# Relational graph attention layer with edge softmax, projection and two layer norms

A Trainium2 kernel in Tile, and a series of changes to it. Each change is traced through the code, then its result is given.

The printed `windowed_path` handles 100000 edges as 196 groups of 512, taken in 66 steps of three groups, the last two steps having two. For each step GpSimd gathers key and value rows into one of six `kvs_` buffers, TensorE spreads the query rows into `qe`, and VectorE forms logits that TensorE turns into `lt`. VectorE scans for the segment maximum, ScalarE takes the exponentials, and `weights` and `weigh` build `wv`, which `sums` adds into `both` through the placement tile `at`. Finished windows go through `norm`, `relations` and `by_node` into `oT`; finished blocks of 128 nodes are projected and pass through two layer norms. Tile orders conflicting accesses by dependencies and by the slots of each tag, and `windowed_path` stands inside `tc.manual_schedule()`, so each engine also keeps the written order. After the loop a hand-ordered tail closes steps 63, 64 and 65, with `room` lending the three PSUM banks of `qe` to other uses.

## The inputs

The reference program's inputs, by name, type and shape:

~~~text
x: float32 [3125, 128]
src: int32 [100000]
dst: int32 [100000]
edge_type_5: int32 [100000]
L0_gnn_W_Q: float32 [5, 8, 128, 16]
L0_gnn_W_K: float32 [5, 8, 128, 16]
L0_gnn_W_V: float32 [5, 8, 128, 16]
L0_gnn_attn_bias: float32 [5, 8]
L0_gnn_out_proj_w: float32 [128, 128]
L0_gnn_out_proj_b: float32 [128]
L0_gnn_ln_gamma: float32 [128]
L0_gnn_ln_beta: float32 [128]
~~~

## The kernel

This version passes the check below. Parts that the changes do not touch are left out, as marked.

~~~python
from contextlib import ExitStack
import concourse.bass as bass
import concourse.tile as tile
from concourse import mybir
from concourse._compat import with_exitstack
from concourse.masks import make_identity
F32 = mybir.dt.float32
BF16 = mybir.dt.bfloat16
I32 = mybir.dt.int32
AF = mybir.ActivationFunctionType
ALU = mybir.AluOpType
AX = mybir.AxisListType
PSUM = bass.MemoryType.PSUM
DRAM = bass.MemoryType.DRAM
P = 128
N = 3125
NT = 25
NP = NT * P
R = 5
HEADS = 8
HD = 16
H = 128
E = 100000
C = 782
EP = P * C
NROW = R * NP
QW = H + HEADS
KVW = 2 * H
SW = H + 2 * HEADS
J = 34
NG = C // J
LN_EPS = 1e-5
BIG = 1e30
NEG4 = -4e9
GE = 512
T = GE // P
NGR = -(-E // GE)
HG = 99
HR = NGR - HG
G3 = 3
STEPS = [G3] * ((NGR - 4) // G3) + [2, 2]
NST = len(STEPS)
G0 = [sum(STEPS[:k]) for k in range(NST + 1)]
AT = [(k, i) for k in range(NST) for i in range(STEPS[k])]
WN = 25
WR = WN * R
RH = 3
QN = 8
QR = QN * R
NTILE = -(-E // P)
LANES = R * HEADS
L3 = G3 * LANES
SEG = 64
WIDE = GE + 2 * SEG
MW = WIDE + 1
PADS = GE - SEG - (E - (NGR - 1) * GE) + (2 * HG - NGR) * (GE - SEG)
PW = H + HEADS
FAR = 4000
AHEAD = 3
KVB = 6
KVA = 3
SHUT = -(2.0 ** 126)
# ... lines 63 to 79 left out
):
    nc = tc.nc
    flag = ctx.enter_context(tc.tile_pool(name="flag", bufs=1))
    n_bad_i = flag.tile([1, 1], I32, name="n_bad_i")
# ... lines 84 to 94 left out
def slack(b):
    n = min(P * b, N)
    e = E * n / N
    return int(5.0 * max(e * (1 - e / E), 0.0) ** 0.5) + 16 if 0 < n < N else 0
def full_at(b):
    last = P * E // N * (b + 1) + slack(b + 1)
    return -(-min(E, last) // GE) - 1 if b < NT - 1 else NGR - 1
def tiles_of(g):
    return -(-min(GE, E - g * GE) // P)
def block_of(g):
    return min(
        b for b in range(NT)
        if b == NT - 1 or P * E // N * (b + 1) - slack(b + 1) >= min(E, (g + 1) * GE)
    )
def windowed_path(
    tc, n_bad_i, x, src, dst, edge_type, w_q, w_k, w_v, attn_bias, out_w, out_b, gamma, beta, out
):
    nc = tc.nc
    ctx = ExitStack()
    const = ctx.enter_context(tc.tile_pool(name="const", bufs=1))
    dram = ctx.enter_context(tc.tile_pool(name="dram", bufs=1, space=DRAM))
    kv_d = dram.tile([((NT - 1) * P + 64) * R, KVW], F32, name="kv_d")
    q_d = dram.tile([NP * R * 3, H], BF16, name="q_d")
    key_d = dram.tile([NGR, GE], BF16, name="key_d")
    msk_d = dram.tile([NGR, MW], BF16, name="msk_d")
    def keep(name, shape, dt=F32):
        return const.tile(shape, dt, name=name)
# ... lines 122 to 134 left out
    def kv_tile(i):
        pool = ctx.enter_context(tc.tile_pool(name=f"kvp{i}", bufs=1))
        return pool.tile([P, T * G3, KVW], F32, name=f"kv{i}")
    early = [kv_tile(i) for i in range(KVA)]
    pre = ExitStack()
    load = pre.enter_context(tc.tile_pool(name="load", bufs=1))
    pps = pre.enter_context(tc.tile_pool(name="pps", bufs=1, space=PSUM))
    work = pre.enter_context(tc.tile_pool(name="work", bufs=2))
# ... lines 143 to 147 left out
    fr = load.tile([1, NGR * T], I32, name="fr")
    nc.vector.memset(fr[:, NTILE:], 0)
    wn = load.tile([2 * R * HEADS, H * HD], F32, name="wn")
    wnq = load.tile([R * HEADS, H * HD], F32, name="wnq")
    def load_x(c0, c1):
        nc.sync.dma_start(
            xn[:, c0:c1, :], x[c0 * P : c1 * P].rearrange("(i p) h -> p i h", p=P)
        )
# ... lines 156 to 170 left out
    def load_rows(name, a, pad):
        t = load.tile([HG, 2, GE], I32, name=name)
        nc.vector.memset(t[:, 1, :], pad)
        nc.sync.dma_start(t[:, 0, :], a[: HG * GE].rearrange("(g i) -> g i", i=GE))
        nc.sync.dma_start(
            t[: HR - 1, 1, :], a[HG * GE : (NGR - 1) * GE].rearrange("(g i) -> g i", i=GE)
        )
        rest = E - (NGR - 1) * GE
        nc.gpsimd.dma_start(
            t[HR - 1 : HR, 1, :rest], a[(NGR - 1) * GE :].rearrange("(g i) -> g i", g=1)
        )
        return t
    mid = SEG + 1
    dst_w = load.tile([HG, 2, mid + GE + SEG], I32, name="dst_w")
    nc.vector.memset(dst_w[:, 1, :], FAR)
    nc.vector.memset(dst_w[:, 0, :mid], -1)
    def rows_of(first, n):
        return bass.AP(
            tensor=dst.tensor, offset=dst.offset + first * GE - mid, ap=[[GE, n], [1, mid + GE + SEG]]
        )
# ... lines 191 to 207 left out
    lr = load.tile([1, NGR], I32, name="lr")
# ... lines 209 to 214 left out
    base = load.tile([HG, 2], I32, name="base")
    def iota(name, pattern, n, base=0, mult=0, dt=F32, pool=const):
        t = pool.tile([P, n], dt, name=name)
        nc.gpsimd.iota(
            t, pattern=pattern, base=base, channel_multiplier=mult,
            allow_small_or_imprecise_dtypes=True,
        )
        return t
# ... lines 223 to 236 left out
    lo = load.tile([1, NGR], F32, name="lo")
    hi = load.tile([1, NGR], F32, name="hi")
# ... lines 239 to 246 left out
    def turn(b):
        tp = pps.tile([P, P], F32, name="tp", tag="tr", bufs=2)
        nc.tensor.transpose(tp, xn[:, b, :], ident)
        xT = work.tile([P, P], F32, name="xT", bufs=6)
        (nc.scalar.copy if b in (1, 3) else nc.vector.tensor_copy)(xT, tp)
        return xT
    xT = {b: turn(b) for b in range(4)}
    wkv = load.tile([P, R, 2, H], F32, name="wkv")
    kv_to = wkv.rearrange("h r s (k d) -> h s r k d", d=HD)
    q_to = wq.rearrange("h r (k d) -> h r k d", d=HD)
    for n, d0 in enumerate(range(0, HD, 4)):
        wp = pps.tile([P, 4, 2, R, HEADS], F32, name="wp", tag="pr", bufs=4)
# ... lines 259 to 267 left out
    def query_weights(d0):
        wp = pps.tile([P, 8, R, HEADS], F32, name="wpq", tag="wp", bufs=2)
        for d in range(8):
            nc.tensor.transpose(
                wp[:, d].rearrange("h r k -> h (r k)"), wnq[:, d0 + d :: HD],
                ident[: R * HEADS, : R * HEADS],
            )
        nc.scalar.copy(q_to[:, :, :, d0 : d0 + 8], wp.rearrange("h d r k -> h r k d"))
    frf = load.tile([1, NGR], F32, name="frf")
    gap = load.tile([P, NGR], F32, name="gap")
    def begins():
        nc.vector.tensor_copy(frf, fr[:, ::T])
        nc.vector.tensor_copy(first, fr[:, ::T])
        nc.vector.tensor_scalar_mul(first15, fr, float(R * 3))
        fp = pps.tile([P, NGR], F32, name="fp", tag="tr", bufs=2)
        nc.tensor.matmul(fp, ones[0:1, :], frf, start=True, stop=True)
        firsts = load.tile([P, NGR], F32, name="firsts")
        nc.vector.tensor_copy(firsts, fp)
        nc.vector.memset(gap[:, 0:1], 0.0)
        nc.vector.tensor_tensor(
            gap[:, 1:], firsts[:, 1:], firsts[:, : NGR - 1], op=ALU.subtract
        )
    def spills():
        nc.vector.scalar_tensor_tensor(
            gap[:, 1:], gap[:, 1:], float(R), nkey[:, T - 1, : NGR - 1],
            op0=ALU.mult, op1=ALU.add,
        )
        nc.vector.tensor_tensor(
            over,
            gap[:, :, None].to_broadcast([P, NGR, R]),
            nrel[:, None, :].to_broadcast([P, NGR, R]),
            op=ALU.is_equal,
        )
    row_in = keep("row_in", [P, 1])
    gather_heads = keep("gather_heads", [P, G3, HEADS])
    def lanes():
        third = load.tile([P, 2], I32, name="third")
# ... lines 305 to 317 left out
    def table(b, xT):
        n_ = P if b < NT - 1 else 64
        kvs = work.tile([P, R * 2, H], F32, name="kvs", bufs=3)
        wf = wkv.rearrange("h r s c -> h (r s) c")
        for n, (c0, c1) in enumerate(((0, 4), (4, 8), (8, 10))):
            pr = pps.tile([P, 4, H], F32, name="pr", tag="pr", bufs=4)
# ... lines 324 to 334 left out
    kvrow = load.tile([HG, 2, GE], F32, name="kvrow")
    keyr = load.tile([HG, 2, GE], F32, name="keyr")
    near = load.tile([HG, 2, T], F32, name="near")
    typr = load.tile([HG, 2, GE], F32, name="typr")
    def keys_a():
        nc.vector.tensor_copy(base, dst_r[:, :, 0])
        basef = load.tile([HG, 2], F32, name="basef")
        nc.vector.tensor_copy(basef, base)
        for s in range(2):
            nc.vector.tensor_scalar(
                keyr[:, s, :], dst_r[:, s, :], basef[:, s : s + 1], float(R),
                op0=ALU.subtract, op1=ALU.mult,
            )
        nc.vector.tensor_copy(near, keyr[:, :, ::P])
    def to_rows(rows, t):
        nc.scalar.dma_start(rows[:HG, :], t[:, 0])
        for p0, p1 in ((0, HR - 1), (HR - 1, HR)):
            nc.scalar.dma_start(rows[HG + p0 : HG + p1, :], t[p0:p1, 1])
    def keys_b():
        nc.vector.tensor_tensor(keyr, keyr, typ_r, op=ALU.add)
        keyb = load.tile([HG, 2, GE], BF16, name="keyb")
        nc.vector.tensor_tensor(
            keyb.rearrange("g s (t i) -> g (s t) i", i=P),
            keyr.rearrange("g s (t i) -> g (s t) i", i=P),
            near.rearrange("g s t -> g (s t)")[:, :, None].to_broadcast([HG, 2 * T, P]),
            op=ALU.subtract,
        )
        to_rows(key_d, keyb)
    def keys_c():
        nc.vector.scalar_tensor_tensor(
            kvrow.rearrange("g s i -> g (s i)"), src_r.rearrange("g s i -> g (s i)"), float(R),
            typ_r.rearrange("g s i -> g (s i)"), op0=ALU.mult, op1=ALU.add,
        )
        nc.scalar.copy(typr, typ_r)
    msk = load.tile([HG, 2, MW], BF16, name="msk")
    def masks_a():
        nc.vector.memset(msk[:, :, WIDE:], -BIG)
        nc.vector.tensor_tensor(
            msk[:, :, :WIDE], dst_w[:, :, :WIDE], dst_w[:, :, 1 : WIDE + 1], op=ALU.not_equal
        )
    def masks_b():
        nc.vector.tensor_scalar_mul(msk[:, :, :WIDE], msk[:, :, :WIDE], -BIG)
        to_rows(msk_d, msk)
    def along(a, s, put):
        ep = pps.tile([P, T, HG], F32, name="ep", tag="wp", bufs=2)
        for t in range(T):
            nc.tensor.transpose(ep[:, t, :], a[:, s, t * P : (t + 1) * P], ident[:HG, :HG])
        n = HR if s else HG
        put(ep[:, :, :n], slice(s * HG, s * HG + n), n)
    def put_idx(ep, g, n):
        nc.vector.tensor_copy(idx[:, :, g], ep)
    def put_key(ep, g, n):
        nc.scalar.mul(nkey[:, :, g], ep, -1.0)
    def turn_types(s):
        ep = pps.tile([P, T, HG], F32, name="ep", tag="wp", bufs=2)
        for t in range(T):
            nc.tensor.transpose(ep[:, t, :], typr[:, s, t * P : (t + 1) * P], ident[:HG, :HG])
        return ep
# ... lines 393 to 404 left out
    def sorted_rows():
        srt = load.tile([HG, 2, GE], BF16, name="srt")
        nc.vector.tensor_tensor(
            srt[:, :, : GE - 1], dst_r[:, :, : GE - 1], dst_r[:, :, 1:], op=ALU.is_gt
        )
        nc.vector.tensor_reduce(vio[:HG, 0:1], srt[:, :, : GE - 1], AX.XY, ALU.add)
    def short_rows():
        lng = load.tile([HG, 2, GE - SEG], BF16, name="lng")
        nc.vector.tensor_tensor(
            lng, dst_r[:, :, : GE - SEG], dst_r[:, :, SEG:], op=ALU.is_equal
        )
        nc.vector.tensor_reduce(vio[:HG, 1:2], lng, AX.XY, ALU.add)
    def sorted_ends():
        lrf = load.tile([1, 2, NGR], F32, name="lrf")
# ... lines 419 to 432 left out
    def short_tiles():
        spans = load.tile([HG, 2, T], F32, name="spans")
# ... lines 435 to 441 left out
        last = load.tile([1, 1], F32, name="last")
# ... lines 443 to 448 left out
    def checks():
        vp = pps.tile([P, 8], F32, name="vp", tag="tr", bufs=2)
        nc.tensor.matmul(vp, ones, vio, start=True, stop=True)
        nc.vector.tensor_reduce(vio[:, 0:1], vp, AX.X, ALU.add)
        nc.vector.tensor_scalar_add(n_bad_i, vio[0:1, 0:1], -float(PADS + 1))
    typ_ep = {}
    def types(s, rs):
        def run():
            if s not in typ_ep:
                typ_ep[s] = turn_types(s)
            for r in rs:
                put_typ(typ_ep[s], s, r)
        return run
# ... lines 462 to 491 left out
    def store_rows(b, q3):
        nc.sync.dma_start(
            q_d[b * P * R * 3 : (b + 1) * P * R * 3, :].rearrange("(p c) h -> p (c h)", c=3 * R),
            q3.rearrange("p r s h -> p (r s h)"),
        )
    first_q = 4
    tps, xts, prs = [], [], []
    for b in range(first_q):
        tp = pps.tile([P, P], F32, name="tp", tag="tr", bufs=2)
        nc.tensor.transpose(tp, xn[:, b, :], ident)
        xt = work.tile([P, P], F32, name="xT", bufs=6)
        nc.scalar.copy(xt, tp)
        q3 = work.tile([P, R, 3, H], BF16, name="q3", bufs=3)
        for c0, c1 in ((0, RH), (RH, R)):
            n_ = c1 - c0
            pr = pps.tile([P, 4, H], F32, name="pr", tag="pr", bufs=4)
            nc.tensor.matmul(pr[:, :n_], xt, wq[:, c0:c1, :], start=True, stop=True)
            nc.scalar.copy(q3[:, c0:c1, 0, :], pr[:, :n_])
            rem = work.tile([P, RH, H], F32, name="rem", bufs=2)
# ... lines 511 to 525 left out
    ow = load.tile([P, H], F32, name="ow")
# ... lines 527 to 534 left out
    op_ = pps.tile([P, P], F32, name="op_", tag="tr", bufs=2)
# ... lines 536 to 538 left out
    ps = ctx.enter_context(tc.tile_pool(name="ps", bufs=1, space=PSUM))
    kvs_ = early + [kv_tile(i) for i in range(KVA, KVB)]
    flow = ctx.enter_context(tc.tile_pool(name="flow", bufs=2))
    live = {}
    def groups(k):
        return range(G0[k], G0[k + 1]) if 0 <= k < NST else ()
    def starts(table, a, b, engine):
        _, at = nc.values_load_multi_w_load_instructions(
            table[0:1, a:b],
            engines=[engine],
            min_val=0,
            max_val=(N - 1) * (R * 3 if table is first15 else 1),
            skip_runtime_bounds_check_because="destinations are nodes",
        )
        return at
    SPE, ACTE = mybir.EngineType.SP, mybir.EngineType.Activation
    def gather(k):
        kv, n = kvs_[k % KVB], len(groups(k))
        for i, g in enumerate(groups(k)):
            for t in range(tiles_of(g)):
                nc.gpsimd.indirect_dma_start(
                    out=kv[:, t * n + i, :], out_offset=None, in_=kv_d[:, :],
                    in_offset=bass.IndirectOffsetOnAxis(ap=idx[:, t, g : g + 1], axis=0),
                )
    def turn_q(b):
        tp = ps.tile([P, P], F32, name="tp", tag="fin")
        nc.tensor.transpose(tp, xn[:, b, :], ident)
        live["tp", b] = tp
    def turned(b):
        live["xT", b] = xT = flow.tile([P, P], F32, name="xTq", bufs=1)
        nc.scalar.copy(xT, live.pop(("tp", b)))
    def queries(b, c0, c1):
        if c0 == 0:
            live["q3", b] = flow.tile([P, R, 3, H], BF16, name="q3", bufs=1)
        pr = ps.tile([P, c1 - c0, H], F32, name="prq", tag="fin")
        nc.tensor.matmul(pr, live["xT", b], wq[:, c0:c1, :], start=True, stop=True)
        live["pr", b, c0] = pr, live["q3", b][:, c0:c1], c1 - c0
    def first_part(b, c0):
        pr, q3, n = live["pr", b, c0]
        nc.scalar.copy(q3[:, :, 0, :], pr)
    def remainder(b, c0):
        pr, q3, n = live.pop(("pr", b, c0))
        nc.vector.tensor_tensor(pr, pr, q3[:, :, 0, :], op=ALU.subtract)
        live["rem", b, c0] = pr, q3
    def second_part(b, c0):
        rem, q3 = live["rem", b, c0]
        nc.scalar.copy(q3[:, :, 1, :], rem)
    def third_part(b, c0):
        rem, q3 = live.pop(("rem", b, c0))
        nc.vector.tensor_tensor(q3[:, :, 2, :], rem, q3[:, :, 1, :], op=ALU.subtract)
    def store_q(b):
        live.pop(("xT", b))
        store_rows(b, live.pop(("q3", b)))
    def fetch(k):
        gs = groups(k)
        n = len(gs)
        kt = flow.tile([3 * QR, G3, GE], BF16, name="kt", bufs=2)
        nc.sync.dma_start(
# ... lines 597 to 599 left out
        qw = flow.tile([3 * QR, T * G3, H], BF16, name="qw", bufs=3)
# ... lines 601 to 604 left out
    def fetch_masks(k):
        n = len(groups(k))
        live["mk", k] = mk = flow.tile([L3, MW], BF16, name="mk", bufs=3)
        rows = msk_d[G0[k] : G0[k] + n]
        nc.sync.dma_start(
            mk[: n * LANES, :],
            bass.AP(tensor=rows.tensor, offset=rows.offset, ap=[[MW, n], [0, LANES], [1, MW]]),
        )
    def spot(k):
        n = len(groups(k))
        hot = flow.tile([3 * QR, G3, GE], BF16, name="hot", bufs=2)
        nc.vector.tensor_scalar(
            hot[:, :n], live.pop(("kt", k))[:, :n], row_in[: 3 * QR], None, op0=ALU.is_equal
        )
        live["hot", k] = hot
    def spread_q(k):
        hot, qw, n = live.pop(("hot", k)), live.pop(("qw", k)), len(groups(k))
        live["qe", k] = qe = ps.tile([P, T * G3, H], F32, name="qe")
        for i in range(n):
            for t in range(T):
                nc.tensor.matmul(
                    qe[:, t * n + i, :], hot[:, i, t * P : (t + 1) * P], qw[:, t * n + i, :],
                    start=True, stop=True,
                )
    def heads(a):
        return a.rearrange("p g (k d) -> p g k d", d=HD)
    def products(k):
        n = T * len(groups(k))
        kv, qe = kvs_[k % KVB], live.pop(("qe", k))
        live["prod", k] = prod = flow.tile([P, T * G3, H], F32, name="prod", bufs=1)
        nc.vector.tensor_tensor(prod[:, :n], kv[:, :n, :H], qe[:, :n], op=ALU.mult)
    def lanes_of(k):
        if ("lx", k) not in live:
            live["lx", k] = flow.tile([P, T * (G3 + 1), R, HEADS], F32, name="lx", bufs=3)
        return live["lx", k]
    def near(a, k, p, i):
        q = slice(p, p + SEG)
        nc.vector.tensor_tensor(
            a,
            live["lg", k][q, i : i + 1, :].to_broadcast([SEG, R, HEADS]),
            shut[q, k, :, i : i + 1].to_broadcast([SEG, R, HEADS]),
            op=ALU.add,
        )
    def logits(k, lg=None):
        n = len(groups(k))
        if lg is None:
            lg = ps.tile([P, T * G3 * HEADS], F32, name="lg", tag="small")
        lg = live["lg", k] = lg[:, : T * n * HEADS].rearrange("p (t k) -> p t k", k=HEADS)
        nc.vector.tensor_reduce(lg, heads(live.pop(("prod", k))[:, : T * n]), AX.X, ALU.add)
        if k:
            near(lanes_of(k - 1)[:SEG, len(groups(k - 1)) + 1], k, 0, 0)
        else:
            nc.vector.memset(lanes_of(0)[P - SEG :, (T - 1) * (G3 + 1)], 0.0)
        lx = lanes_of(k)
        nc.vector.tensor_tensor(
            lx.rearrange("p (t j) r k -> p t j r k", t=T)[:, :, 1 : n + 1],
            lg[:, :, None, :].to_broadcast([P, T * n, R, HEADS]).rearrange(
                "p (t i) r k -> p t i r k", t=T
            ),
            shut[:, k, :, : T * n].rearrange("p r n -> p n r")[:, :, :, None].to_broadcast(
                [P, T * n, R, HEADS]
            ).rearrange("p (t i) r k -> p t i r k", t=T),
            op=ALU.add,
        )
        del live["lg", k]
    def pass_on(k):
        n = len(groups(k))
        if k + 1 < NST:
            nc.scalar.copy(
                lanes_of(k + 1)[P - SEG :, (T - 1) * (G3 + 1)],
                live["lx", k][P - SEG :, (T - 1) * (G3 + 1) + n],
            )
        else:
            nc.vector.memset(live["lx", k][:SEG, n + 1], 0.0)
    def turned_lanes(k, c, p, w, j):
        n = len(groups(k))
        nc.tensor.transpose(
            live["lt", k][: n * LANES, c : c + w],
            live["lx", k][p : p + w, j : j + n].rearrange("p g r k -> p (g r k)"),
            ident[p : p + w, p : p + w],
        )
    def turn_logits(k, room=None):
        live["lt", k] = ps.tile([L3, 4 * GE // 2], F32, name="lt") if room is None else room
        for t in range(T):
            turned_lanes(k, 2 * SEG + t * P, 0, P, t * (G3 + 1) + 1)
        turned_lanes(k, SEG, P - SEG, SEG, (T - 1) * (G3 + 1))
    def turn_next(k):
        turned_lanes(k, 2 * SEG + GE, 0, SEG, 2)
        del live["lx", k]
    def keep_logits(k):
        n = len(groups(k)) * LANES
        ls = flow.tile([L3, GE], F32, name="ls", bufs=3)
        nc.scalar.copy(ls[:n], live["lt", k][:n, 2 * SEG : 2 * SEG + GE])
        live["ls", k] = ls
    def scans(k):
        n = len(groups(k)) * LANES
        mk, lt = live.pop(("mk", k)), live["lt", k][:n, SEG : SEG + WIDE]
        nc.vector.tensor_tensor_scan(
            lt, mk[:n, :WIDE], lt, -BIG, op0=ALU.add, op1=ALU.max
        )
        nc.vector.tensor_tensor_scan(
            lt[:, ::-1], mk[:n, WIDE:0:-1], lt[:, ::-1], -BIG, op0=ALU.add, op1=ALU.max
        )
    def less_max(k):
        n = len(groups(k)) * LANES
        lt, ls = live.pop(("lt", k)), live["ls", k]
        nc.vector.scalar_tensor_tensor(
            ls[:n], lt[:n, 2 * SEG : 2 * SEG + GE], floor[:n], ls[:n],
            op0=ALU.max, op1=ALU.subtract,
        )
    def exps(k):
        n = len(groups(k)) * LANES
        ls = live["ls", k]
        nc.scalar.activation(ls[:n], ls[:n], AF.Exp, scale=-0.25)
    def turn_exps(k, tag="small"):
        n = len(groups(k))
        ls = live.pop(("ls", k))
        ex = ps.tile([P, T * G3, HEADS], F32, name="ex", tag=tag)[:, : T * n]
        for t in range(T):
            nc.tensor.matmul(
                ex[:, t * n : (t + 1) * n], ls[: n * LANES, t * P : (t + 1) * P],
                gather_heads[: n * LANES, :n], start=True, stop=True,
            )
        live["ex", k] = ex
    def weights(k, wv=None):
        n = T * len(groups(k))
        if wv is None:
            wv = flow.tile([P, T * G3, PW], F32, name="wv")
        nc.scalar.copy(wv[:, :n, H:], live["ex", k])
        live["wv", k] = wv
    def weigh(k):
        n = T * len(groups(k))
        wv, kv, ex = live["wv", k], kvs_[k % KVB], live.pop(("ex", k))
        nc.vector.tensor_tensor(
            heads(wv[:, :n, :H]), heads(kv[:, :n, H:]),
            ex[:, :, :, None].to_broadcast([P, n, HEADS, HD]), op=ALU.mult,
        )
    def places(g):
        at = flow.tile([P, T, WR], F32, name="at", bufs=5)
        n = tiles_of(g)
        for t in range(n):
            nc.scalar.activation(
                at[:, t, :], row_at[:, :WR], AF.Abs, bias=nkey[:, t, g : g + 1], scale=1.0
            )
        nc.scalar.activation(at[:, :n], at[:, :n], AF.Relu, bias=1.0, scale=-1.0)
        live["at", g] = at
    def sums(g):
        k, i = AT[g]
        n = len(groups(k))
        if i == 0 and ("both", k) not in live:
            live["both", k] = ps.tile([P, G3 * (PW + HEADS)], F32, name="both")
        pp = total(k)[:, i]
        at, wv = live.pop(("at", g)), live["wv", k]
        end = tiles_of(g) - 1
        for t in range(end + 1):
            if g and t == end:
                last, j = AT[g - 1]
                nc.tensor.matmul(
                    pp[:R], over[:, g, :],
                    live["wv", last][:, (T - 1) * len(groups(last)) + j, :],
                    start=False, stop=False,
                )
            nc.tensor.matmul(
                pp[:WR], at[:, t, :], wv[:, t * n + i, :], start=(t == 0), stop=(t == end)
            )
        if i == 0:
            live.pop(("wv", k - 1), None)
    def total(k):
        return live["both", k][:, : G3 * PW].rearrange("p (g c) -> p g c", g=G3)
    def norm(k):
        n, pp = len(groups(k)), total(k)
        tot = live["both", k][:, G3 * PW :].rearrange("p (g c) -> p g c", g=G3)[:WR, :n]
        nc.vector.tensor_scalar_add(tot, pp[:WR, :n, H:PW], 1e-12)
        den = flow.tile([WR, G3, HEADS], F32, name="den", bufs=1)[:, :n]
        nc.vector.reciprocal(den, tot)
        o5 = flow.tile([WR, G3, H], F32, name="o5")
        nc.vector.tensor_tensor(
            o5[:, :n].rearrange("p g (k d) -> p g k d", d=HD),
            pp[:WR, :n, :H].rearrange("p g (k d) -> p g k d", d=HD),
            den[:, :, :, None].to_broadcast([WR, n, HEADS, HD]),
            op=ALU.mult,
        )
        live["o5", k] = o5
        live.pop(("both", k))
    def relations(k):
        o5 = live.pop(("o5", k))
        live["nodes", k] = nodes = ps.tile([P, G3, WN], F32, name="nodes", tag="fin")
        for i, g in enumerate(groups(k)):
            nc.tensor.matmul(nodes[:, i], o5[:, i], rsum[:WR], start=True, stop=True)
    def by_node(k):
        for i, f in enumerate(starts(first, G0[k], G0[k + 1], ACTE)):
            nc.scalar.copy(oT[:, bass.ds(f, WN)], live["nodes", k][:, i])
    def project(b, tag="fin"):
        n = min(P, N - b * P)
        pj = ps.tile([P, H], F32, name="pj", tag=tag)
        nc.tensor.matmul(pj[:n], oT[:, b * P : b * P + n], out_wT, start=True, stop=False)
        nc.tensor.matmul(pj[:n], ones[0:1, :n], lift, start=False, stop=True)
        live["pj", b] = pj
    def pair():
        return flow.tile([P, 2, nc.vector.BN_AGGR_DIM], F32, name="mv", bufs=4)
    def moments(mv, h, n):
        stats = flow.tile([P, nc.vector.BN_STATS_DIM], F32, name="stats")
        nc.vector.bn_stats(stats[:n], h)
        nc.vector.bn_aggr(mv[:n], stats[:n])
    def shifted(b):
        n = min(P, N - b * P)
        if ("mv", b) not in live:
            live["mv", b] = pair()
            nc.vector.memset(live["mv", b], 0.0)
        xb = xn[:, b, :]
        nc.vector.tensor_tensor(xb[:n], xb[:n], beta_t[:n], op=ALU.add)
    def residual(b):
        n = min(P, N - b * P)
        xb = xn[:, b, :]
        h = flow.tile([P, H], F32, name="h", bufs=3)
        nc.vector.tensor_tensor(h[:n], live.pop(("pj", b))[:n], xb[:n], op=ALU.add)
        moments(live["mv", b][:, 0, :], h[:n], n)
        live["h", b] = h
    def roots(b, c0=0, c1=2):
        sd = flow.tile([P, 2], F32, name="sd")
        nc.scalar.activation(
            sd[:, c0:c1], live["mv", b][:, c0:c1, 1], AF.Sqrt, bias=eps_t, scale=1.0
        )
        live["sd", b] = sd, c0, c1
    def norms(b):
        sd, c0, c1 = live.pop(("sd", b))
        mv = live["mv", b]
        nc.vector.reciprocal(sd[:, c0:c1], sd[:, c0:c1])
        if b < NT and c0 == 0:
            n = min(P, N - b * P)
            h = live.pop(("h", b))
            nc.vector.scalar_tensor_tensor(
                h[:n], h[:n], mv[:n, 0, 0:1], gamma_t[:n], op0=ALU.subtract, op1=ALU.mult
            )
            y = flow.tile([P, H], F32, name="y")
            nc.vector.scalar_tensor_tensor(
                y[:n], h[:n], sd[:n, 0:1], xn[:n, b, :], op0=ALU.mult, op1=ALU.add
            )
            if ("mv", b + 1) not in live:
                live["mv", b + 1] = pair()
                nc.vector.memset(live["mv", b + 1], 0.0)
            nxt = live["mv", b + 1]
            moments(nxt[:, 1, :], y[:n], n)
            live["y", b] = y
        if b and c1 == 2:
            n = min(P, N - (b - 1) * P)
            z = flow.tile([P, H], F32, name="z")
            nc.vector.tensor_scalar(
                z[:n], live.pop(("y", b - 1))[:n], mv[:n, 1, 0:1], sd[:n, 1:2],
                op0=ALU.subtract, op1=ALU.mult,
            )
            live["z", b - 1] = z
    def store_z(b):
        n = min(P, N - b * P)
        nc.sync.dma_start(out[b * P : b * P + n, :], live.pop(("z", b))[:n, :])
    done_at = {b: min(AT[full_at(b)][0] + 3, NST + 1) for b in range(NT)}
    for b in range(1, NT):
        done_at[b] = max(done_at[b], done_at[b - 1] + 1)
# ... lines 863 to 881 left out
    def take(k):
        if k + 3 < NST:
            fetch(k + 3)
        if k + 1 < NST:
            fetch_masks(k + 1)
        if block_at.get(k - 2):
            store_z(block_at[k - 2] - 1)
    def finish(k):
        if groups(k):
            norm(k)
            relations(k)
            by_node(k)
    def shares(k):
        scans(k)
        less_max(k)
        exps(k)
    def exped(k):
        turn_exps(k)
        weights(k)
    def lanes_turned(k):
        turn_logits(k)
        keep_logits(k)
    for k in range(NST - 1):
        new, old = k >= 1, bool(groups(k - 2))
        q0 = q_at.get(k)
        q, c0, c1 = (
            (q_at[k - 1], 0, RH) if k - 1 in q_at
            else (q_at[k - 2], RH, R) if k - 2 in q_at else (None, 0, 0)
        )
        done, rooted = block_at.get(k), block_at.get(k - 1)
        sum_g, place_g = list(groups(k - 2)), list(groups(k - 2))[1:]
        def place_next():
            if place_g:
                places(place_g.pop(0))
        def sum_next():
            if sum_g:
                sums(sum_g.pop(0))
        while gathered + 1 < NST and gathered + 1 <= k + AHEAD:
            gathered += 1
            gather(gathered)
        if q is not None:
            queries(q, c0, c1)
        if old:
            exped(k - 2)
        if new:
            lanes_turned(k - 1)
        if q is not None:
            first_part(q, c0)
        products(k)
        spread_q(k + 1)
        if q is not None:
            remainder(q, c0)
            second_part(q, c0)
        place_next()
        if groups(k - 3):
            norm(k - 3)
        if q is not None:
            third_part(q, c0)
        if groups(k - 3):
            relations(k - 3)
            by_node(k - 3)
        if old:
            weigh(k - 2)
        sum_next()
        logits(k)
        pass_on(k)
        if q0 is not None:
            turn_q(q0)
            turned(q0)
        place_next()
        if new:
            turn_next(k - 1)
        if k + 2 < NST:
            spot(k + 2)
        sum_next()
        if done is not None:
            project(done)
        if new:
            shares(k - 1)
        take(k)
        if c0:
            store_q(q)
        if groups(k - 1):
            places(G0[k - 1])
        sum_next()
        if rooted is not None:
            norms(rooted)
        if done is not None:
            shifted(done)
            residual(done)
            if k < NST - 2:
                roots(done)
    k = NST - 1
    o = k - 2
    rest = [b for b in range(NT) if done_at[b] >= k]
    begun = rest[0] - 1
    assert done_at[begun] == k - 1 and rest == [NT - 2, NT - 1]
    assert full_at(rest[0]) < G0[k] and len(groups(k)) == 2
    exped(o)
    lanes_turned(k - 1)
    places(G0[o] + 1)
    products(k)
    norm(o - 1)
    relations(o - 1)
    by_node(o - 1)
    weigh(o)
    sums(G0[o])
    room = ps.tile([P, T * G3, H], F32, name="qe").rearrange("p n h -> p (n h)")
    logits(k, room[:, 2 * GE :])
    turn_next(k - 1)
    places(G0[o] + 2)
    pass_on(k)
    turn_logits(k, room[:L3, : 2 * GE])
    turn_next(k)
    sums(G0[o] + 1)
    scans(k - 1)
    places(G0[k - 1])
    keep_logits(k)
    less_max(k - 1)
    exps(k - 1)
    scans(k)
    exped(k - 1)
    less_max(k)
    exps(k)
    weigh(k - 1)
    sums(G0[o] + 2)
    turn_exps(k, "lt")
    weights(k, kvs_[(k - 3) % KVB][:, :, :PW])
    weigh(k)
    live["both", k - 1] = room[:, 2 * GE : 2 * GE + G3 * (PW + HEADS)]
    places(G0[k - 1] + 1)
    sums(G0[k - 1])
    roots(begun)
    places(G0[k])
    norm(o)
    relations(o)
    by_node(o)
    norms(begun)
    for b in rest:
        shifted(b)
    roots(rest[0], 1, 2)
    store_z(begun - 1)
    norms(rest[0])
    store_z(begun)
    sums(G0[k - 1] + 1)
    places(G0[k] + 1)
    norm(k - 1)
    sums(G0[k])
    relations(k - 1)
    by_node(k - 1)
    sums(G0[k] + 1)
    project(rest[0], "small")
    norm(k)
    residual(rest[0])
    roots(rest[0], 0, 1)
    relations(k)
    by_node(k)
    project(rest[1])
    norms(rest[0])
    residual(rest[1])
    roots(rest[1])
    norms(rest[1])
    store_z(rest[0])
    roots(NT, 1, 2)
    norms(NT)
    store_z(rest[1])
    ctx.close()
@with_exitstack
# ... lines 1050 to 1065 left out
):
    nc = tc.nc
    const = ctx.enter_context(tc.tile_pool(name="const", bufs=1))
    dram = ctx.enter_context(tc.tile_pool(name="dram", bufs=1, space=DRAM))
    ps = ctx.enter_context(tc.tile_pool(name="ps", bufs=1, space=PSUM))
    q_tab = dram.tile([NROW + 1, QW], F32, name="q_tab")
    kv_tab = dram.tile([NROW + 1, KVW], F32, name="kv_tab")
    presorted = dram.tile([EP, 2], I32, name="presorted")
    by_pair = dram.tile([EP, 2], I32, name="by_pair")
    states = dram.tile([EP + 1, SW], F32, name="states")
    edges = ctx.enter_context(tc.tile_pool(name="edges", bufs=1))
    pay = edges.tile([P, C, 2], I32, name="pay")
    pos = edges.tile([P, C], F32, name="pos")
    pos_i = edges.tile([P, C], I32, name="pos_i")
    ones_c = edges.tile([P, C], F32, name="ones_c")
    nc.vector.memset(ones_c, 1.0)
    load_ctx = ExitStack()
    load = load_ctx.enter_context(tc.tile_pool(name="load", bufs=1))
    def load_edges(name, a, pad):
        t = load.tile([P, C], I32, name=name)
        nc.vector.memset(t, pad)
        for p0, p1 in ((0, 112), (112, 127)):
            rows = a[p0 * C : p1 * C]
            nc.sync.dma_start(t[p0:p1, :], rows.rearrange("(p c) -> p c", c=C))
        rest = E - 127 * C
        nc.sync.dma_start(t[127:128, :rest], a[127 * C : E].rearrange("(p c) -> p c", p=1))
        return t
    dst_t = load_edges("dst_t", dst, 0)
    typ_t = load_edges("typ_t", edge_type, R)
    src_t = load_edges("src_t", src, 0)
    x_t = const.tile([P, NT, H], F32, name="x_t")
# ... lines 1097 to 1100 left out
    ident = const.tile([P, P], F32, name="ident")
    make_identity(nc, ident)
    step_i = const.tile([P, P], I32, name="step_i")
    nc.gpsimd.iota(step_i, pattern=[[1, P]], base=0, channel_multiplier=-1)
    lane = const.tile([P, P], BF16, name="lane")
# ... lines 1106 to 1108 left out
    row0 = const.tile([P, 1], F32, name="row0")
# ... lines 1110 to 1116 left out
    before = const.tile([P, P], F32, name="before")
    nc.vector.tensor_scalar(before, step_i, 0.0, None, op0=ALU.is_gt)
    upto = const.tile([P, P], F32, name="upto")
    nc.vector.tensor_scalar(upto, step_i, 0.0, None, op0=ALU.is_ge)
    ones = const.tile([P, P], F32, name="ones")
    nc.vector.memset(ones, 1.0)
    zeros = const.tile([1, KVW], F32, name="zeros")
# ... lines 1124 to 1133 left out
    def scatter(table, group):
        for j in range(C):
            st = nc.gpsimd.indirect_dma_start(
                out=table[:, :],
                out_offset=bass.IndirectOffsetOnAxis(ap=pos_i[:, j : j + 1], axis=0),
                in_=pay[:, j, :],
                in_offset=None,
            )
            tc.declare_no_dep(st.ins, group=group, reason="every edge has a row of its own")
            tc.add_to_no_dep_group(group, st.ins)
    digit = load.tile([P, C], I32, name="digit")
    here = load.tile([P, C], F32, name="here")
    run = load.tile([P, C], F32, name="run")
    off = load.tile([P, 1], F32, name="off")
    so_far = load.tile([P, 1], F32, name="so_far")
    value = load.tile([P, 1], F32, name="value")
    def rank_by_digit(n_values):
# ... lines 1151 to 1153 left out
        with tc.For_i(0, n_values, 1):
            nc.vector.tensor_scalar(here, digit, value, None, op0=ALU.is_equal)
            nc.vector.tensor_tensor_scan(run, ones_c, here, 0.0, op0=ALU.mult, op1=ALU.add)
            both = ps.tile([P, 2], F32, name="small", tag="small", bufs=2)
# ... lines 1158 to 1173 left out
    gamma_t = const.tile([P, H], F32, name="gamma_t")
    nc.sync.dma_start(gamma_t, gamma.partition_broadcast(P))
    beta_t = const.tile([P, H], F32, name="beta_t")
    nc.sync.dma_start(beta_t, beta.partition_broadcast(P))
    out_b_t = const.tile([P, H], F32, name="out_b_t")
    nc.sync.dma_start(out_b_t, out_b.partition_broadcast(P))
    eps_t = const.tile([P, 1], F32, name="eps_t")
    nc.vector.memset(eps_t, LN_EPS)
    def transposed(in_, name):
        t = ps.tile([P, P], F32, name=name, tag="tr", bufs=2)
        nc.tensor.transpose(t, in_, ident)
        return t
    out_wT = const.tile([P, H], F32, name="out_wT")
    with tc.tile_pool(name="proj", bufs=2) as proj:
        w = proj.tile([P, 3 * R, H], F32, name="w", bufs=1)
# ... lines 1189 to 1194 left out
        bias4 = proj.tile([P, R, HEADS], F32, name="bias4", bufs=1)
        nc.scalar.dma_start(bias4, attn_bias.partition_broadcast(P))
        nc.vector.tensor_scalar_mul(bias4, bias4, 4.0)
        ow = proj.tile([P, H], F32, name="ow", bufs=1)
# ... lines 1199 to 1202 left out
        for i in range(NT):
            xT = proj.tile([P, P], F32, name="xT")
            nc.vector.tensor_copy(xT, transposed(x_t[:, i, :], "xT_ps"))
            qs = proj.tile([P, R, QW], F32, name="qs")
            kvs = proj.tile([P, R, 2, H], F32, name="kvs")
            kvf = kvs.rearrange("p r s h -> p (r s) h")
            for n, (b0, b1) in enumerate(((0, 4), (4, 7), (7, 11), (11, 15))):
                pr = ps.tile([P, 4, H], F32, name="pr", bufs=3)
# ... lines 1211 to 1223 left out
    last_i = const.tile([P, P], I32, name="last_i")
    with tc.tile_pool(name="hist", bufs=2) as hist:
        digit_i = hist.tile([P, 2, C], I32, name="digit_i", bufs=1)
        nc.vector.tensor_scalar(digit_i[:, 0, :], pay[:, :, 1], P - 1, None, op0=ALU.bitwise_and)
        nc.vector.tensor_scalar(digit_i[:, 1, :], pay[:, :, 1], 7, None, op0=ALU.arith_shift_right)
        digits = hist.tile([P, 2, C], BF16, name="digits", bufs=1)
        nc.vector.tensor_copy(digits, digit_i)
        table = ps.tile([P, P], F32, name="table", tag="acc")
        for g in range(NG):
            hot = hist.tile([P, 2, J, P], BF16, name="hot")
# ... lines 1234 to 1248 left out
        n_edges = hist.tile([P, P], F32, name="n_edges", bufs=1)
        nc.vector.tensor_copy(n_edges, table)
        ends = ps.tile([P, 2, P], F32, name="ends", tag="acc")
        nc.tensor.matmul(ends[:, 0, :], upto, n_edges, start=True, stop=True)
        nc.tensor.matmul(ends[:, 1, :], ones, n_edges, start=True, stop=True)
        first = hist.tile([P, P + 1], F32, name="first", bufs=1)
# ... lines 1255 to 1259 left out
        last = hist.tile([P, P], F32, name="last", bufs=1)
# ... lines 1261 to 1263 left out
    idx = edges.tile([P, C, 2], I32, name="idx")
    nc.sync.dma_start(idx, by_pair.rearrange("(p c) w -> p c w", c=C))
    reset = edges.tile([P, C], F32, name="reset")
# ... lines 1267 to 1269 left out
    trail = const.tile([P, SW], F32, name="trail")
    state_rows = states[:EP].rearrange("(p c) w -> p c w", c=C)
    with tc.tile_pool(name="flow", bufs=2) as flow:
        old = None
        for g in range(NG):
            j0 = g * J
            q = flow.tile([P, J, QW], F32, name="q")
            kv = flow.tile([P, J, KVW], F32, name="kv")
# ... lines 1278 to 1287 left out
            st = flow.tile([P, J, SW], F32, name="st")
# ... lines 1289 to 1292 left out
            lg = flow.tile([P, J, HEADS], F32, name="lg")
# ... lines 1294 to 1307 left out
            ex = flow.tile([P, 2, J, HEADS], F32, name="ex")
# ... lines 1309 to 1345 left out
    with tc.tile_pool(name="carry", bufs=1) as carry:
        key0 = carry.tile([P, 1], F32, name="key0")
        nc.vector.tensor_copy(key0, idx[:, 0, 1:2])
        key1 = carry.tile([P, 1], F32, name="key1")
        nc.vector.tensor_copy(key1, idx[:, C - 1, 1:2])
        same = carry.tile([P, P], F32, name="same")
# ... lines 1352 to 1359 left out
        shut = carry.tile([P, P], F32, name="shut")
# ... lines 1361 to 1364 left out
        wide = carry.tile([P, HEADS, P], F32, name="wide")
# ... lines 1366 to 1368 left out
        cm = carry.tile([P, HEADS], F32, name="cm")
        nc.vector.tensor_reduce(cm, wide, AX.X, ALU.max)
        part = carry.tile([P, HEADS, P], F32, name="part")
# ... lines 1372 to 1380 left out
        came = ps.tile([P, H + HEADS], F32, name="came", tag="acc")
# ... lines 1382 to 1386 left out
        lead = carry.tile([P, C], F32, name="lead")
        nc.vector.tensor_scalar(lead, idx[:, :, 1], key0, None, op0=ALU.is_equal)
        end = carry.tile([P, 1], F32, name="end")
        nc.vector.tensor_reduce(end, lead, AX.X, ALU.add)
        end_i = carry.tile([P, 1], I32, name="end_i")
        nc.vector.tensor_tensor(end_i, end, row0, op=ALU.add)
        got = carry.tile([P, SW], F32, name="got")
# ... lines 1394 to 1399 left out
        new = carry.tile([P, SW], F32, name="new")
        nm = new[:, H + HEADS :]
        nc.vector.tensor_tensor(nm, got[:, H + HEADS :], cm, op=ALU.max)
        f = carry.tile([P, 2, HEADS], F32, name="f")
# ... lines 1404 to 1406 left out
        add = carry.tile([P, H + HEADS], F32, name="add")
# ... lines 1408 to 1424 left out
    with tc.tile_pool(name="node", bufs=3) as node:
        def normed(y, h):
            stats = node.tile([P, nc.vector.BN_STATS_DIM], F32, name="stats")
            nc.vector.bn_stats(stats, h)
            mv = node.tile([P, nc.vector.BN_AGGR_DIM], F32, name="mv")
            nc.vector.bn_aggr(mv, stats)
            sd = node.tile([P, 1], F32, name="sd")
            nc.scalar.activation(sd, mv[:, 1:2], AF.Sqrt, bias=eps_t, scale=1.0)
            nc.vector.reciprocal(sd, sd)
            nc.vector.tensor_scalar(y, h, mv[:, 0:1], sd, op0=ALU.subtract, op1=ALU.mult)
        for i in range(NT):
            sg = node.tile([P, R, SW], F32, name="sg")
# ... lines 1437 to 1444 left out
            den = node.tile([P, R, HEADS], F32, name="den")
            nc.vector.tensor_scalar_add(den, sg[:, :, H : H + HEADS], 1e-12)
            nc.vector.reciprocal(den, den)
            o5 = node.tile([P, R, HEADS, HD], F32, name="o5")
# ... lines 1449 to 1455 left out
            o = node.tile([P, H], F32, name="o")
            nc.vector.tensor_reduce(o, o5.rearrange("p r k d -> p (k d) r"), AX.X, ALU.add)
            oT = node.tile([P, P], F32, name="oT")
            nc.scalar.copy(oT, transposed(o, "o_ps"))
            pj = ps.tile([P, H], F32, name="pj", tag="pr", bufs=3)
            nc.tensor.matmul(pj, oT, out_wT, start=True, stop=True)
            h = node.tile([P, H], F32, name="h")
            nc.vector.tensor_tensor(h, pj, out_b_t, op=ALU.add)
            nc.vector.tensor_tensor(h, h, x_t[:, i, :], op=ALU.add)
            y = node.tile([P, H], F32, name="y")
# ... lines 1466 to 1469 left out
            z = node.tile([P, H], F32, name="z")
# ... lines 1471 to 1473 left out
_INS = [
# ... lines 1475 to 1487 left out
def kernel(**inputs):
# ... lines 1489 to 1493 left out
    for name in _INS:
        a = np.ascontiguousarray(inputs[name])
        arrays[f"in_{name}"] = a
        args.append(
            nc.dram_tensor(f"in_{name}", a.shape, mybir.dt.from_np(a.dtype), kind="ExternalInput").ap()
        )
    args.append(nc.dram_tensor("out_0", (N, H), F32, kind="ExternalOutput").ap())
# ... lines 1501 to 1505 left out
~~~

## The check

Each version is built for the chip and then run in the instruction-level simulator with its race detector on. The run must end, and the outputs must be finite and agree with the reference within bounds. A version can fail by a data race (a PSUM bank conflict among them), a semaphore race, a deadlock, NaN or inf, wrong values, a read of memory that it has not written, or a refusal by the build. The simulator fills memory that was never written with NaN and refuses most reads of bytes that still belong to an earlier tile. Tile gives a tile its slot at its first write; tiles of one tag take their slots in the order in which the code first writes them, while other ready work may be reordered; a deadlock over slots is found when the kernel is built.

## Change 1, to the kernel above

This one passes the check and is taken as given; some later changes start from it.

~~~diff
--- before.py
+++ after.py
@@ -716,10 +716,10 @@
         n = len(groups(k)) * LANES
         ls = live["ls", k]
         nc.scalar.activation(ls[:n], ls[:n], AF.Exp, scale=-0.25)
-    def turn_exps(k, tag="small"):
+    def turn_exps(k):
         n = len(groups(k))
         ls = live.pop(("ls", k))
-        ex = ps.tile([P, T * G3, HEADS], F32, name="ex", tag=tag)[:, : T * n]
+        ex = ps.tile([P, T * G3, HEADS], F32, name="ex", tag="small")[:, : T * n]
         for t in range(T):
             nc.tensor.matmul(
                 ex[:, t * n : (t + 1) * n], ls[: n * LANES, t * P : (t + 1) * P],
@@ -820,17 +820,14 @@
         nc.vector.tensor_tensor(h[:n], live.pop(("pj", b))[:n], xb[:n], op=ALU.add)
         moments(live["mv", b][:, 0, :], h[:n], n)
         live["h", b] = h
-    def roots(b, c0=0, c1=2):
+    def roots(b):
         sd = flow.tile([P, 2], F32, name="sd")
-        nc.scalar.activation(
-            sd[:, c0:c1], live["mv", b][:, c0:c1, 1], AF.Sqrt, bias=eps_t, scale=1.0
-        )
-        live["sd", b] = sd, c0, c1
+        nc.scalar.activation(sd, live["mv", b][:, :, 1], AF.Sqrt, bias=eps_t, scale=1.0)
+        live["sd", b] = sd
     def norms(b):
-        sd, c0, c1 = live.pop(("sd", b))
-        mv = live["mv", b]
-        nc.vector.reciprocal(sd[:, c0:c1], sd[:, c0:c1])
-        if b < NT and c0 == 0:
+        sd, mv = live.pop(("sd", b)), live.pop(("mv", b))
+        nc.vector.reciprocal(sd, sd)
+        if b < NT:
             n = min(P, N - b * P)
             h = live.pop(("h", b))
             nc.vector.scalar_tensor_tensor(
@@ -846,7 +843,7 @@
             nxt = live["mv", b + 1]
             moments(nxt[:, 1, :], y[:n], n)
             live["y", b] = y
-        if b and c1 == 2:
+        if b:
             n = min(P, N - (b - 1) * P)
             z = flow.tile([P, H], F32, name="z")
             nc.vector.tensor_scalar(
@@ -895,9 +892,9 @@
         scans(k)
         less_max(k)
         exps(k)
-    def exped(k):
+    def exped(k, wv=None):
         turn_exps(k)
-        weights(k)
+        weights(k, wv)
     def lanes_turned(k):
         turn_logits(k)
         keep_logits(k)
@@ -969,8 +966,7 @@
         if done is not None:
             shifted(done)
             residual(done)
-            if k < NST - 2:
-                roots(done)
+            roots(done)
     k = NST - 1
     o = k - 2
     rest = [b for b in range(NT) if done_at[b] >= k]
@@ -981,68 +977,64 @@
     lanes_turned(k - 1)
     places(G0[o] + 1)
     products(k)
+    room = ps.tile([P, T * G3, H], F32, name="qe").rearrange("p n h -> p (n h)")
+    logits(k, room[:, 2 * GE :])
+    weigh(o)
+    turn_next(k - 1)
+    pass_on(k)
+    turn_logits(k, room[:L3, : 2 * GE])
+    turn_next(k)
+    scans(k - 1)
     norm(o - 1)
     relations(o - 1)
     by_node(o - 1)
-    weigh(o)
     sums(G0[o])
-    room = ps.tile([P, T * G3, H], F32, name="qe").rearrange("p n h -> p (n h)")
-    logits(k, room[:, 2 * GE :])
-    turn_next(k - 1)
+    keep_logits(k)
     places(G0[o] + 2)
-    pass_on(k)
-    turn_logits(k, room[:L3, : 2 * GE])
-    turn_next(k)
-    sums(G0[o] + 1)
-    scans(k - 1)
-    places(G0[k - 1])
-    keep_logits(k)
     less_max(k - 1)
     exps(k - 1)
     scans(k)
-    exped(k - 1)
     less_max(k)
     exps(k)
+    sums(G0[o] + 1)
+    places(G0[k - 1])
+    exped(k - 1)
     weigh(k - 1)
     sums(G0[o] + 2)
-    turn_exps(k, "lt")
-    weights(k, kvs_[(k - 3) % KVB][:, :, :PW])
+    places(G0[k - 1] + 1)
+    exped(k, kvs_[(k - 3) % KVB][:, :, :PW])
     weigh(k)
     live["both", k - 1] = room[:, 2 * GE : 2 * GE + G3 * (PW + HEADS)]
-    places(G0[k - 1] + 1)
     sums(G0[k - 1])
-    roots(begun)
     places(G0[k])
     norm(o)
     relations(o)
     by_node(o)
+    sums(G0[k - 1] + 1)
+    places(G0[k] + 1)
     norms(begun)
     for b in rest:
         shifted(b)
-    roots(rest[0], 1, 2)
-    store_z(begun - 1)
-    norms(rest[0])
-    store_z(begun)
-    sums(G0[k - 1] + 1)
-    places(G0[k] + 1)
     norm(k - 1)
     sums(G0[k])
     relations(k - 1)
     by_node(k - 1)
     sums(G0[k] + 1)
     project(rest[0], "small")
+    store_z(begun - 1)
     norm(k)
-    residual(rest[0])
-    roots(rest[0], 0, 1)
     relations(k)
     by_node(k)
+    residual(rest[0])
+    roots(rest[0])
     project(rest[1])
     norms(rest[0])
+    store_z(rest[0] - 1)
     residual(rest[1])
     roots(rest[1])
     norms(rest[1])
     store_z(rest[0])
-    roots(NT, 1, 2)
+    roots(NT)
     norms(NT)
     store_z(rest[1])
     ctx.close()
~~~

## Change 2, to the kernel above

~~~diff
--- before.py
+++ after.py
@@ -755,17 +755,15 @@
             live["both", k] = ps.tile([P, G3 * (PW + HEADS)], F32, name="both")
         pp = total(k)[:, i]
         at, wv = live.pop(("at", g)), live["wv", k]
-        end = tiles_of(g) - 1
-        for t in range(end + 1):
-            if g and t == end:
+        for t in range(T):
+            if g and t == T - 1:
                 last, j = AT[g - 1]
                 nc.tensor.matmul(
-                    pp[:R], over[:, g, :],
-                    live["wv", last][:, (T - 1) * len(groups(last)) + j, :],
+                    pp[:R], over[:, g, :], live["wv", last][:, t * len(groups(last)) + j, :],
                     start=False, stop=False,
                 )
             nc.tensor.matmul(
-                pp[:WR], at[:, t, :], wv[:, t * n + i, :], start=(t == 0), stop=(t == end)
+                pp[:WR], at[:, t, :], wv[:, t * n + i, :], start=(t == 0), stop=(t == T - 1)
             )
         if i == 0:
             live.pop(("wv", k - 1), None)
~~~

The change makes `sums` multiply all `T` tiles of every group and always puts the `over` matmul before tile `T - 1`. Two things are to be checked: whether every tile `at[:, t, :]` that `sums` reads for the last group has been written by `places`, and whether the `wv` entries for that group's tiles without gathered edges are finite and add nothing to `pp`.

Group 195 holds 100000 - 195 * 512 = 160 edges, so `tiles_of(195)` is 2. `places` keeps `n = tiles_of(g)`: for this group its `Abs` activations write `at[:, 0, :]` and `at[:, 1, :]`, and its `Relu` covers `at[:, :n]`. Nothing writes tiles 2 and 3. Tag `at` has five slots for 196 tiles, so the bytes there were last written for an earlier group; five groups back is group 190. In `sums(G0[k] + 1)` the matmuls for `t` 0 and 1 read written data. At `t` 2 the stationary operand is `at[:, 2, :]`, bytes that still belong to the earlier tile, and the simulator refuses that read.

The `wv` entries are written. Step 65 has `n` 2, so tiles 2 and 3 are entries 5 and 7. `gather` skips them in `kvs_[5]`, but step 59 with `n` 3 filled entries 0 to 11 there, and `weigh` writes all eight products. Adding nothing would need zero placements or zero `wv` entries, and nothing writes placements of this group for those tiles; a chip would multiply by another group's placements.

Verdict: it reads memory that it has not written, or goes out of bounds.

Result: the version read memory that it had not written, or went out of bounds.

~~~text
RuntimeError: Attempt to read data for sbuf tensor at_13332 (id: 1190) accessed memory that's potentially conflicting with
  - at_13174 (line 743, id: 1170)
~~~

## Change 3, on top of change 1

~~~diff
--- before.py
+++ after.py
@@ -726,10 +726,9 @@
                 gather_heads[: n * LANES, :n], start=True, stop=True,
             )
         live["ex", k] = ex
-    def weights(k, wv=None):
+    def weights(k):
         n = T * len(groups(k))
-        if wv is None:
-            wv = flow.tile([P, T * G3, PW], F32, name="wv")
+        wv = flow.tile([P, T * G3, PW], F32, name="wv")
         nc.scalar.copy(wv[:, :n, H:], live["ex", k])
         live["wv", k] = wv
     def weigh(k):
@@ -892,9 +891,9 @@
         scans(k)
         less_max(k)
         exps(k)
-    def exped(k, wv=None):
+    def exped(k):
         turn_exps(k)
-        weights(k, wv)
+        weights(k)
     def lanes_turned(k):
         turn_logits(k)
         keep_logits(k)
@@ -977,11 +976,11 @@
     lanes_turned(k - 1)
     places(G0[o] + 1)
     products(k)
-    room = ps.tile([P, T * G3, H], F32, name="qe").rearrange("p n h -> p (n h)")
-    logits(k, room[:, 2 * GE :])
+    logits(k)
     weigh(o)
     turn_next(k - 1)
     pass_on(k)
+    room = ps.tile([P, T * G3, H], F32, name="qe").rearrange("p n h -> p (n h)")
     turn_logits(k, room[:L3, : 2 * GE])
     turn_next(k)
     scans(k - 1)
@@ -1002,7 +1001,7 @@
     weigh(k - 1)
     sums(G0[o] + 2)
     places(G0[k - 1] + 1)
-    exped(k, kvs_[(k - 3) % KVB][:, :, :PW])
+    exped(k)
     weigh(k)
     live["both", k - 1] = room[:, 2 * GE : 2 * GE + G3 * (PW + HEADS)]
     sums(G0[k - 1])
~~~

The change gives the last step's `lg` a `small` tile and its weights a `wv` tile from `flow`, in place of `room` and a `kvs_` buffer. Two things are to be checked: whether `lg` can get the `small` slot of `ex` although `weigh(o)` stands later, and whether the last `wv` can get a slot although `sums(G0[k - 1])` still reads the `wv` of step `o`.

Pool `ps` has `bufs=1`, so tag `small` has one slot. In the tail `k` is 65 and `o` is 63. `exped(o)` puts `ex` there; its readers are the ScalarE copy in `weights(o)` and the VectorE multiply in `weigh(o)`. `logits(k)` now takes `lg` from the same tag, and its first write, `nc.vector.tensor_reduce(lg, ...)`, stands before `weigh(o)`. `products(k)` has made `prod`, so the reduce is next on VectorE and lacks only its slot. The copy completes, one reader of two. The multiply stands behind the reduce, and under `tc.manual_schedule()` VectorE issues its instructions in the written order. The reduce waits for the slot, the slot for the multiply, the multiply for the reduce.

Tag `wv` has two slots, held by steps 63 and 64. The remaining reader of 63 is the `over` matmul in `sums(G0[k - 1])` on TensorE, while the waiting write is a ScalarE copy. The matmuls of that call need `at`, `over`, the `wv` of steps 63 and 64 and `room`, all made earlier, so this wait would open. The circle at `lg` stands ahead of it.

Verdict: it deadlocks.

Result: the version deadlocked.

~~~text
DeadlockException: Deadlock detected!
Tile lg_13184 (needed by I-13185, InstTensorReduce from kernel.py::653) is waiting for a slot of tag 'small' of pool 'ps' (bufs=1); all of that tag's slots are held by ex_13161.
If the tiles on a line above must be live at the same time, raise bufs= for their tag or give some of them another tag.
  line 1492, in kernel: with tile.TileContext(nc) as tc:
~~~

## Change 4, on top of change 1

~~~diff
--- before.py
+++ after.py
@@ -751,7 +751,7 @@
     def sums(g):
         k, i = AT[g]
         n = len(groups(k))
-        if i == 0 and ("both", k) not in live:
+        if i == 0:
             live["both", k] = ps.tile([P, G3 * (PW + HEADS)], F32, name="both")
         pp = total(k)[:, i]
         at, wv = live.pop(("at", g)), live["wv", k]
~~~

The change makes `sums` allocate a new `both` tile at the first group of every step, even where `live["both", k]` is already set. Two things are to be checked: whether the `both` tile of step `k - 1` can get its slot although `norm(o)` stands after `sums(G0[k - 1])`, and whether `norm(k - 1)` reads the same tile that the matmuls of `sums` filled.

Tag `both` has one slot. With `k` 65 and `o` 63, the first matmul of `sums(G0[k - 1])` writes the new tile of step 64 and waits on TensorE until the tile of step 63 is released. The last accesses to that tile are in `norm(o)`, on VectorE. They need the sums of groups 189 to 191, which stand earlier on TensorE, and the `den` and `o5` slots, whose earlier tiles are already read. Ahead of `norm(o)` on VectorE is `weigh(k)`; its `ex` comes from `exped(k)`, also before the waiting matmul. Nothing that `norm(o)` needs lies behind the wait, so the slot comes free.

At group 192 `i` is 0, and `live["both", k]` is bound to the new tile before `pp = total(k)[:, i]`. Group 193 has `i` 1 and takes its `pp` from the same entry. `norm(k - 1)` reads that entry and pops it; the binding to `room` is replaced before any use. `sums(G0[k])` stands after `norm(k - 1)`, so step 65 gets the slot in turn. In the loop no `both` entry exists at `i` 0, so nothing changes there.

Verdict: it passes the check.

Result: the version passed the check.

## Change 5, on top of change 1

~~~diff
--- before.py
+++ after.py
@@ -755,17 +755,15 @@
             live["both", k] = ps.tile([P, G3 * (PW + HEADS)], F32, name="both")
         pp = total(k)[:, i]
         at, wv = live.pop(("at", g)), live["wv", k]
-        end = tiles_of(g) - 1
-        for t in range(end + 1):
-            if g and t == end:
+        for t in range(T):
+            if g and t == T - 1:
                 last, j = AT[g - 1]
                 nc.tensor.matmul(
-                    pp[:R], over[:, g, :],
-                    live["wv", last][:, (T - 1) * len(groups(last)) + j, :],
+                    pp[:R], over[:, g, :], live["wv", last][:, t * len(groups(last)) + j, :],
                     start=False, stop=False,
                 )
             nc.tensor.matmul(
-                pp[:WR], at[:, t, :], wv[:, t * n + i, :], start=(t == 0), stop=(t == end)
+                pp[:WR], at[:, t, :], wv[:, t * n + i, :], start=(t == 0), stop=(t == T - 1)
             )
         if i == 0:
             live.pop(("wv", k - 1), None)
~~~

The change makes `sums` run over all `T` tiles of each group, with the `over` matmul always placed before tile `T - 1`. Two things are to be checked: whether `places` has written every tile of `at` that `sums` reads for the last group, and whether the last group's `wv` entries for tiles that `gather` skips are finite and carry no weight into `pp`.

In `places` the count is `n = tiles_of(g)`, and both the `Abs` loop and the `Relu` stop at it. For groups 0 to 194 it is 4, equal to `T`. Group 195 starts at edge 99840 and has 160 edges, so its count is 2 and `at[:, 2, :]` and `at[:, 3, :]` receive no write. The tile sits in one of five slots that earlier groups used in turn; group 190 is five before it. `sums(G0[k] + 1)` now runs `t` through 0, 1, 2, 3. The third matmul takes `at[:, 2, :]` as an operand: those bytes belong to the earlier tile, so the simulator refuses the read.

On the `wv` side `n` is 2, and the tiles that `gather` skips are entries 5 and 7. `kvs_[65 % KVB]` is buffer 5, whose entries 0 to 11 step 59 filled, so `products` and `weigh` have data and write all eight entries. With the bound `end` gone, nothing in `sums` keeps them out of `pp`, and nothing writes zeros to `at` there. On a chip, leftover placements of another group would multiply them.

Verdict: it reads memory that it has not written, or goes out of bounds.

Result: the version read memory that it had not written, or went out of bounds.

~~~text
RuntimeError: Attempt to read data for sbuf tensor at_13310 (id: 1183) accessed memory that's potentially conflicting with
  - at_13176 (line 743, id: 1171)
~~~

## Change 6, on top of change 1

~~~diff
--- before.py
+++ after.py
@@ -645,10 +645,9 @@
             shut[q, k, :, i : i + 1].to_broadcast([SEG, R, HEADS]),
             op=ALU.add,
         )
-    def logits(k, lg=None):
+    def logits(k):
         n = len(groups(k))
-        if lg is None:
-            lg = ps.tile([P, T * G3 * HEADS], F32, name="lg", tag="small")
+        lg = ps.tile([P, T * G3 * HEADS], F32, name="lg", tag="small")
         lg = live["lg", k] = lg[:, : T * n * HEADS].rearrange("p (t k) -> p t k", k=HEADS)
         nc.vector.tensor_reduce(lg, heads(live.pop(("prod", k))[:, : T * n]), AX.X, ALU.add)
         if k:
@@ -977,11 +976,11 @@
     lanes_turned(k - 1)
     places(G0[o] + 1)
     products(k)
-    room = ps.tile([P, T * G3, H], F32, name="qe").rearrange("p n h -> p (n h)")
-    logits(k, room[:, 2 * GE :])
+    logits(k)
     weigh(o)
     turn_next(k - 1)
     pass_on(k)
+    room = ps.tile([P, T * G3, H], F32, name="qe").rearrange("p n h -> p (n h)")
     turn_logits(k, room[:L3, : 2 * GE])
     turn_next(k)
     scans(k - 1)
~~~

The change makes `logits` always take a `small` tile for `lg` and allocates `room` only after `pass_on(k)`. Two things are to be checked: whether the last `lg` can get the slot that `ex` of step `o` holds, given that `weigh(o)` stands after `logits(k)`, and whether `room` gets the `qe` slot only after `products(k)` has read the earlier `qe`.

`lg` and `ex` share tag `small`, one slot in a pool with `bufs=1`. In the loop `weigh(k - 2)` stands before `logits(k)`, so `ex` is read out before `lg` is first written. In the tail the order is `exped(o)`, `products(k)`, `logits(k)`, `weigh(o)`. `ex` of step 63 holds the slot until both `weights(o)` and `weigh(o)` have read it. The first write of `lg` is a `tensor_reduce` on VectorE; its operand `prod` is ready after `products(k)`, so it comes up and waits for the slot. `weigh(o)` is a `tensor_tensor` on VectorE behind it. Under `tc.manual_schedule()` that engine issues its instructions in the written order, so the multiply cannot pass the reduce. One slot, zero free, and the last read that would free it sits behind the write that wants it.

`room` is first written by the transposes of `turn_logits(k, room[:L3, : 2 * GE])`. The earlier `qe` has its only reader in `products(k)`, which stands before `logits(k)`. That slot is in order; the circle at `lg` comes ahead of it.

Verdict: it deadlocks.

Result: the version deadlocked.

~~~text
DeadlockException: Deadlock detected!
Tile lg_13184 (needed by I-13185, InstTensorReduce from kernel.py::652) is waiting for a slot of tag 'small' of pool 'ps' (bufs=1); all of that tag's slots are held by ex_13161.
If the tiles on a line above must be live at the same time, raise bufs= for their tag or give some of them another tag.
  line 1492, in kernel: with tile.TileContext(nc) as tc:
~~~

## Change 7, to the kernel above

~~~diff
--- before.py
+++ after.py
@@ -746,12 +746,12 @@
             nc.scalar.activation(
                 at[:, t, :], row_at[:, :WR], AF.Abs, bias=nkey[:, t, g : g + 1], scale=1.0
             )
-        nc.scalar.activation(at[:, :n], at[:, :n], AF.Relu, bias=1.0, scale=-1.0)
+        nc.scalar.activation(at, at, AF.Relu, bias=1.0, scale=-1.0)
         live["at", g] = at
     def sums(g):
         k, i = AT[g]
         n = len(groups(k))
-        if i == 0 and ("both", k) not in live:
+        if i == 0:
             live["both", k] = ps.tile([P, G3 * (PW + HEADS)], F32, name="both")
         pp = total(k)[:, i]
         at, wv = live.pop(("at", g)), live["wv", k]
~~~

The change applies the `Relu` in `places` to the whole `at` tile and makes `sums` allocate a `both` tile at every step's first group. Two things are to be checked: whether every tile of `at` that the `Relu` reads for the last group has been written, and whether the `both` tile of step `k - 1` can get its slot although `norm(o)` stands after `sums(G0[k - 1])`.

`places` still sets `n = tiles_of(g)` and runs its `Abs` activations over `range(n)`. Group 195 holds 160 edges, so `n` is 2 and only `at[:, 0, :]` and `at[:, 1, :]` are written. The `Relu` now reads all of `at`, tiles 2 and 3 included. Tag `at` has five slots, so those bytes still belong to an earlier group's tile, five back to group 190. The simulator refuses that read in `places(G0[k] + 1)`. A chip would not be harmed: leftover finite placements would pass through the `Relu`, and `sums` stops at `end`, which is 1.

`both` has one slot, held by step 63 when `sums(G0[k - 1])` wants it on TensorE. `norm(o)` releases it on VectorE, and the sums it needs stand before that wait. The VectorE work ahead of it ends with `weigh(k)`, whose `ex` from `turn_exps(k, "lt")` also stands before. The slot comes free, so the build closes no circle here, and the kernel runs on to the unwritten half of the last `at`.

Verdict: it reads memory that it has not written, or goes out of bounds.

Result: the version read memory that it had not written, or went out of bounds.

~~~text
RuntimeError: Attempt to read data for sbuf tensor at_13333 (id: 1190) accessed memory that's potentially conflicting with
  - at_13174 (line 743, id: 1170)
~~~
